# Attention query feature-map finish moved from the Vector engine to GpSimd, with stage-one step order and the stage boundary waits rearranged

A Trainium2 kernel in raw Bass, reviewed for correctness before it was run.

## The reference

~~~python
import numpy as np
import jax
import jax.numpy as jnp
def _softmax(x, axis=-1):
    return jax.nn.softmax(x, axis=axis)
def _gelu(x):
    return jax.nn.gelu(x, approximate=True)
def _silu(x):
    return jax.nn.silu(x)
def _sigmoid(x):
    return jax.nn.sigmoid(x)
def _layernorm(x, axis=-1, eps=1e-05):
    m = jnp.mean(x, axis=axis, keepdims=True)
    v = jnp.var(x, axis=axis, keepdims=True)
    return (x - m) / jnp.sqrt(v + eps)
def _scatter_add(tgt, idx, src, axis=0):
    return tgt.at[idx].add(src)
def _segment_sum(src, seg, n):
    return jax.ops.segment_sum(src, seg, n)
kernel_name = 'mk_seq_preln_d1_jaxref_r4_37a244'
def setup_inputs(seed: int=0):
    np.random.seed(seed)
    _w = jnp.asarray
    def _L0_attn_setup():
        import jax, jax.numpy as jnp
        import numpy as np
        EPS = 1e-06
        def _feature_map(x):
            return jax.nn.elu(x) + 1.0
        key = jax.random.key(seed)
        ks = jax.random.split(key, 4)
        B, L, C = (4, 2048, 256)
        s = 1.0 / np.sqrt(C)
        x = jax.random.normal(ks[0], (B, L, C), dtype=jnp.float32)
        Wq = jax.random.normal(ks[1], (C, C), dtype=jnp.float32) * s
        Wk = jax.random.normal(ks[2], (C, C), dtype=jnp.float32) * s
        Wv = jax.random.normal(ks[3], (C, C), dtype=jnp.float32) * s
        bq = jnp.zeros((C,), jnp.float32)
        bk = jnp.zeros((C,), jnp.float32)
        bv = jnp.zeros((C,), jnp.float32)
        return {'x': x, 'Wq': Wq, 'bq': bq, 'Wk': Wk, 'bk': bk, 'Wv': Wv, 'bv': bv}
    _L0_attn_in = _L0_attn_setup()
    def _L0_ffn_setup():
        import jax, jax.numpy as jnp
        import numpy as np
        D_MODEL = 256
        NUM_EXPERTS = 8
        HIDDEN = 1024
        TOP_K = 2
        key = jax.random.key(seed)
        ks = jax.random.split(key, 6)
        x = jax.random.normal(ks[0], (2, 256, D_MODEL), dtype=jnp.float32)
        gate_w = jax.random.normal(ks[1], (NUM_EXPERTS, D_MODEL), dtype=jnp.float32) * (1.0 / np.sqrt(D_MODEL))
        w1 = jax.random.normal(ks[2], (NUM_EXPERTS, HIDDEN, D_MODEL), dtype=jnp.float32) * (1.0 / np.sqrt(D_MODEL))
        b1 = jax.random.normal(ks[3], (NUM_EXPERTS, HIDDEN), dtype=jnp.float32) * 0.01
        w2 = jax.random.normal(ks[4], (NUM_EXPERTS, D_MODEL, HIDDEN), dtype=jnp.float32) * (1.0 / np.sqrt(HIDDEN))
        b2 = jax.random.normal(ks[5], (NUM_EXPERTS, D_MODEL), dtype=jnp.float32) * 0.01
        return {'x': x, 'gate_w': gate_w, 'w1': w1, 'b1': b1, 'w2': w2, 'b2': b2}
    _L0_ffn_in = _L0_ffn_setup()
    _d = {'L0_attn_x': _L0_attn_in['x'], 'L0_attn_Wq': _L0_attn_in['Wq'], 'L0_attn_bq': _L0_attn_in['bq'], 'L0_attn_Wk': _L0_attn_in['Wk'], 'L0_attn_bk': _L0_attn_in['bk'], 'L0_attn_Wv': _L0_attn_in['Wv'], 'L0_attn_bv': _L0_attn_in['bv'], 'L0_ffn_gate_w': _L0_ffn_in['gate_w'], 'L0_ffn_w1': _L0_ffn_in['w1'], 'L0_ffn_b1': _L0_ffn_in['b1'], 'L0_ffn_w2': _L0_ffn_in['w2'], 'L0_ffn_b2': _L0_ffn_in['b2']}
    _x0 = _d['L0_attn_x']
    _d['L0_attn_x'] = jax.random.normal(jax.random.fold_in(jax.random.key(seed), 1), (1, 4096, 256), dtype=_x0.dtype)
    del _x0
    return _d
def reference(L0_attn_x, L0_attn_Wq, L0_attn_bq, L0_attn_Wk, L0_attn_bk, L0_attn_Wv, L0_attn_bv, L0_ffn_gate_w, L0_ffn_w1, L0_ffn_b1, L0_ffn_w2, L0_ffn_b2):
    def _L0_attn_ref(x, Wq, bq, Wk, bk, Wv, bv):
        import jax, jax.numpy as jnp
        import numpy as np
        EPS = 1e-06
        def _feature_map(x):
            return jax.nn.elu(x) + 1.0
        B, L, C = x.shape
        H = 8
        D = C // H
        q = x @ Wq + bq
        k = x @ Wk + bk
        v = x @ Wv + bv
        q = q.reshape(B, L, H, D)
        k = k.reshape(B, L, H, D)
        v = v.reshape(B, L, H, D)
        Q = _feature_map(q)
        K = _feature_map(k)
        v_len = jnp.asarray(L, v.dtype)
        v_scaled = v / v_len
        KV = jnp.einsum('nshd,nshv->nhdv', K, v_scaled)
        Z = 1.0 / (jnp.einsum('nlhd,nhd->nlh', Q, K.sum(axis=1)) + EPS)
        out = jnp.einsum('nlhd,nhdv,nlh->nlhv', Q, KV, Z) * v_len
        return out.reshape(B, L, C)
    def _L0_ffn_ref(x, gate_w, w1, b1, w2, b2):
        import jax, jax.numpy as jnp
        import numpy as np
        D_MODEL = 256
        NUM_EXPERTS = 8
        HIDDEN = 1024
        TOP_K = 2
        B, S, D = x.shape
        xf = x.reshape(-1, D)
        T = xf.shape[0]
        gate_logits = xf @ gate_w.T
        gate_probs = jax.nn.softmax(gate_logits, axis=-1)
        topk_scores, topk_idx = jax.lax.top_k(gate_probs, TOP_K)
        topk_scores = topk_scores / jnp.sum(topk_scores, axis=-1, keepdims=True)
        combine = jnp.zeros((T, NUM_EXPERTS), dtype=x.dtype)
        combine = combine.at[jnp.arange(T)[:, None], topk_idx].set(topk_scores)
        h = jax.nn.relu(jnp.einsum('td,ehd->teh', xf, w1) + b1)
        expert_out = jnp.einsum('teh,edh->ted', h, w2) + b2
        out = jnp.einsum('ted,te->td', expert_out, combine)
        return out.reshape(B, S, D)
    x = L0_attn_x
    x = x + _L0_attn_ref(_layernorm(x, axis=-1), L0_attn_Wq, L0_attn_bq, L0_attn_Wk, L0_attn_bk, L0_attn_Wv, L0_attn_bv)
    x = x + _L0_ffn_ref(_layernorm(x, axis=-1), L0_ffn_gate_w, L0_ffn_w1, L0_ffn_b1, L0_ffn_w2, L0_ffn_b2)
    return x
_drawn_inputs = setup_inputs
def setup_inputs(seed=0):
    import zlib
    import numpy as np
    out = dict(_drawn_inputs(seed))
    spreads = {'L0_attn_bq': (0.0, 0.8), 'L0_attn_bk': (0.0, 0.8), 'L0_attn_bv': (0.0, 0.1)}
    factors = {'L0_attn_Wq': 2.801, 'L0_ffn_b1': 8.0, 'L0_ffn_b2': 8.0}
    for name, (base, spread) in spreads.items():
        noise = np.random.default_rng([zlib.crc32(name.encode()), seed]).standard_normal(out[name].shape)
        drawn = base * np.exp(spread * noise) if base else spread * noise
        out[name] = jnp.asarray(drawn.astype(out[name].dtype))
    for name, factor in factors.items():
        out[name] = (out[name] * factor).astype(out[name].dtype)
    return out
~~~

## The kernel before

This version passed the check below.

Parts that the change does not touch are left out, as marked.

~~~python
from contextlib import ExitStack
import concourse.bass as bass
from concourse import mybir
ALU = mybir.AluOpType
ACT = mybir.ActivationFunctionType
AX = mybir.AxisListType
F32 = mybir.dt.float32
F16 = mybir.dt.float16
I32 = mybir.dt.int32
RMAX = bass.bass_isa.ReduceOp.max
P = 128
GT = 4
LN_EPS = 1e-5
ATT_EPS = 1e-6
ZBOUND = 16.0
ZSCALE = 1024.0
TOP = 2.0 ** 14
TINY = 1e-12
def dyn(i, n=1):
    return bass.DynSlice(i, n)
def early(number, count):
    return isinstance(number, int) and number < count
def staged(eng, n, steps, turn=2, alike=None):
    alike = alike or n
    lags = max(lag for _, lag in steps)
    def slot(i, u, number=None):
        for f, lag in steps:
            if number is None or lag <= number < n + lag:
# ... lines 29 to 37 left out
def attention_moe(nc, x, wq, bq, wk, bk, wv, bv, gate_w, w1, b1, w2, b2, out):
    T, C = x.shape
    E = gate_w.shape[2]
    HC = b1.shape[2]
    CC = C // P
    NH = 8
    D = C // NH
    HB = P // D
    NG = T // (GT * P)
    TS = 2 * P
    PAIRS, SINGLES = 2 * T // TS, E
    NT = PAIRS + SINGLES
    CAP = T + P
    ROW = C + 16
    COMB, TOK = C, C + E
    assert PAIRS % 4 == 0
    RING = 4
    VW = D + 1
    NHC = HB * VW
    PIECE = HC * C
    assert 2 * E == 2 * NG and NG % 2 == 0
    scratch = nc.dram_tensor("rows_by_expert", [E * CAP + TS, ROW], I32, kind="Internal").ap()
    qt_dram = nc.dram_tensor("q_transposed", [NG, P, CC * GT * P], F32, kind="Internal").ap()
    x_v = x.rearrange("(g p j) c -> g p (j c)", p=P, j=GT)
    out_v = out.rearrange("(g p j) c -> g p (j c)", p=P, j=GT)
    with ExitStack() as ctx:
        def sb(name, shape, dt=F32, scope=ctx):
            return scope.enter_context(nc.sbuf_tensor(name, shape, dt))
        def sem(name):
            return ctx.enter_context(nc.semaphore(name))
        ps = ctx.enter_context(nc.psum_tensor("ps", [P, 8, 512], F32))
# ... lines 69 to 151 left out
        idx = sb("idx", [P, 2, 2, GT], I32, scope=s12)
        past = [sb(f"past{k}", [1, n, E + 2], scope=s12) for k, n in enumerate((PAIRS, SINGLES))]
        here = [sb(f"here{k}", [1, n, E + 1], scope=s12) for k, n in enumerate((PAIRS, SINGLES))]
        where = [sb(f"where{k}", [1, 2, n], scope=s12) for k, n in enumerate((PAIRS, SINGLES))]
# ... lines 156 to 167 left out
        names = """consts kv_ones pad_out spare_out b2_in
            stats1 aggr1 rstd1 z1 zt_psum zt_sb q_psum q_act q_done kv_psum kv_biased k_act k_done kv_sum
            kvbd wabs wabs_all wscale_s wscale whi wlo
            num_psum dens rdens att x2_done stats2 aggr2 rstd2 z2_done z2t_psum z2t_sb row_data
            logit_psum gate_steps gap_exp rank_psum placed pl_steps
            h_steps h_scales b1_all tab_steps tab_p tab_s tables pads_out
            l1_psum hx_done hi_done lo_done l2_psum yu_done yv_done y_done added""".split()
        s = {n: sem(n) for n in names}
        (consts, kv_ones, pad_out, spare_out, b2_in,
         stats1, aggr1, rstd1, z1, zt_psum, zt_sb, q_psum, q_act, q_done, kv_psum, kv_biased, k_act,
         k_done, kv_sum, kvbd, wabs, wabs_all, wscale_s, wscale, whi, wlo,
         num_psum, dens, rdens, att, x2_done, stats2, aggr2, rstd2, z2_done, z2t_psum, z2t_sb,
         row_data, logit_psum, gate_steps, gap_exp, rank_psum, placed, pl_steps,
         h_steps, h_scales, b1_all, tab_steps, tab_p, tab_s, tables, pads_out,
         l1_psum, hx_done, hi_done, lo_done, l2_psum, yu_done, yv_done, y_done, added) = (s[n] for n in names)
        params_in = sem("params_in")
        x_in = [sem("x_in0"), sem("x_in1")]
        w_in = [sem("w_in0"), sem("w_in1")]
        qt_out = [sem("qt_out0"), sem("qt_out1")]
        qt_in = [sem("qt_in0"), sem("qt_in1")]
        x2_out = [sem("x2_out0"), sem("x2_out1")]
        scattered = [sem("scattered0"), sem("scattered1")]
        rows_in = [sem(f"rows_in{u}") for u in range(RING)]
        zhi, zlo, zin_psum, zin_sb, meta_done = (sem(n) for n in ("zhi", "zlo", "zin_psum", "zin_sb", "meta_done"))
        NPARAM = 8
        NCONST = 9
        pool_go, dve_go = sem("pool_go"), sem("dve_go")
        RSTEPS = 12
        GS, GAP_AT = 19, 11
        ctx.enter_context(nc.allow_low_precision(reason="row numbers, summed in float32 into int32, are exact"))
        def halves(j):
            return 1 if isinstance(j, int) and j >= PAIRS else 2
# ... lines 200 to 210 left out
        def _(sp):
# ... lines 212 to 227 left out
            sp.dma_start(scratch[E * CAP:E * CAP + TS].rearrange("(p s) r -> p s r", p=P),
                         pad[:].unsqueeze(1).broadcast_to([P, TS // P, ROW])).then_inc(spare_out, 16)
            def load_x(i, u):
                if not early(i, 1):
                    sp.wait_ge(z1, GT * (2 * i + u - 1))
# ... lines 233 to 235 left out
            def load2(i, u):
# ... lines 237 to 243 left out
                sp.wait_ge(qt_out[u], 16 * H2)
                if not early(i, 1):
                    sp.wait_ge(num_psum, GT * (g - 1))
                sp.dma_start(qt[:, u].rearrange("p c n -> p (c n)"),
                             qt_dram[dyn(g)].rearrange("a p n -> p (a n)")).then_inc(qt_in[u], 16)
            def store_q(i, u):
                if isinstance(i, int) and 2 * i + u == NG - 1:
                    load2(0, 0)
                sp.wait_ge(q_done, CC * (2 * i + u + 1))
                sp.dma_start(qt_dram[dyn(2 * i + u)].rearrange("a p n -> p (a n)"),
                             qt[:, u].rearrange("p c n -> p (c n)")).then_inc(qt_out[u], 16)
            def load_w1(i, u):
                if not early(i, 1):
                    sp.wait_ge(wlo, 2 * i + u - 1)
                    load_w(i, u)
            staged(sp, NG, [(load_x, 0), (store_q, 3), (load_w1, 1)])
            def load_w2(i, u):
                sp.wait_ge(wlo, NG + 2 * i + u - 1)
                load_w(i + H2, u)
            def store_x2(i, u):
                sp.wait_ge(x2_done, 2 * i + u + 1)
                sp.dma_start(out_v[dyn(2 * i + u)].rearrange("a p n -> p (a n)"),
                             x2[:, u].rearrange("p j c -> p (j c)")).then_inc(x2_out[u], 16)
            staged(sp, NG, [(lambda i, u: None if early(2 * i + u, 1) else load2(i, u), 0),
                            (store_x2, 2), (load_w2, 1)])
            sp.wait_ge(tab_steps, 1)
            for e in range(E):
                r = sp.value_load(pad_row[0:1, e:e + 1], min_val=0, max_val=E * CAP - P)
                sp.dma_start(scratch[dyn(r, P)], pad[:]).then_inc(pads_out, 16)
            sp.wait_ge(tables, 1)
            sp.wait_ge(spare_out, 16)
# ... lines 275 to 277 left out
            def load_rows(i, u):
# ... lines 279 to 287 left out
                H = halves(j)
                sp.dma_start(rin[:, u, 0:H].rearrange("p h r -> p (h r)"),
                             scratch[dyn(r, H * P)].rearrange("(p h) r -> p (h r)", p=P)).then_inc(rows_in[u], 16)
            staged(sp, NT, [(load_rows, 0)], turn=RING, alike=PAIRS)
        @block.gpsimd
        def _(pool):
# ... lines 294 to 297 left out
            g.memset(kv[:].rearrange("p j h w -> p (j h) w")[:, :, D:VW], 1.0).then_inc(kv_ones, 1)
            pool.wait_ge(consts, 3)
            g.affine_select(out=ident[:], in_=ident[:], compare_op=ALU.not_equal, fill=1.0, base=0,
                            pattern=[[-1, P]], channel_multiplier=1).then_inc(consts, 1)
# ... lines 302 to 307 left out
            g.iota(tok_ids[:], pattern=[[GT * P, NG], [1, GT]], base=0, channel_multiplier=GT).then_inc(pad_out, 1)
            def all_max(n, u):
                pool.wait_ge(wabs, n + 1)
                if not early(n, 2):
                    pool.wait_ge(wscale, n - 1)
                pool.sem_inc(pool_go, 1)
                g.partition_all_reduce(amr[:, u:u + 1], am[:, u:u + 1], P, RMAX).then_inc(wabs_all, 1)
            def low_half(e, n, kind):
                pool.wait_ge(whi, 2 * (n + 1))
                if kind == 0:
                    hi, lo = w1s[:, dyn(e), 0].rearrange("p a m n -> p (a m n)"), w1s[:, dyn(e), 1].rearrange("p a m n -> p (a m n)")
                    g.tensor_tensor(lo, stage[:, 0], hi, ALU.subtract).then_inc(wlo, 1)
                else:
                    hi = w2s[:, dyn(e), :, 0].rearrange("p a h c -> p (a h) c")
                    lo = w2s[:, dyn(e), :, 1].rearrange("p a h c -> p (a h) c")
                    g.tensor_tensor(lo, stage[:, 1].rearrange("p (h c) -> p h c", h=HC), hi,
                                    ALU.subtract).then_inc(wlo, 1)
            staged(pool, NG, [(lambda i, u: all_max(2 * i + u, u), 0), (lambda i, u: low_half(i, 2 * i + u, u), 1)])
            pool.wait_ge(h_steps, 1)
            g.partition_all_reduce(b1maxr[:], b1max[:], P, RMAX).then_inc(b1_all, 1)
            def scatter(i, u):
                n = 2 * i + u
                pool.wait_ge(placed, n + 1)
                pool.wait_ge(row_data, 2 * (n + 1))
                pool.sem_inc(pool_go, 1)
                for j in range(GT):
                    for k in range(2):
                        g.indirect_dma_start(
                            out=scratch, out_offset=bass.IndirectOffsetOnAxis(ap=idx[:, u, k, j:j + 1], axis=0),
                            in_=rows[:, u, j], in_offset=None).then_inc(scattered[u], 16)
            def low_and_scatter(i, u):
                last = isinstance(i, int) and 2 * i + u == NG - 1
                if last:
                    scatter(i, u)
                low_half(i + NG // 2, NG + 2 * i + u, u)
                if not last:
                    scatter(i, u)
            staged(pool, NG, [(lambda i, u: all_max(NG + 2 * i + u, u), 0), (low_and_scatter, 1)])
            for u in range(2):
                pool.wait_ge(x2_out[u], 8 * NG)
            def add_rows(i, u):
                j = RING * i + u
                for h in range(halves(j)):
                    n = granules(j) + h
                    pool.wait_ge(y_done, n + 1)
                    if not early(n, 1):
                        pool.wait_ge(added, 16 * n)
                    pool.sem_inc(pool_go, 1)
                    g.indirect_dma_start(
                        out=out, out_offset=bass.IndirectOffsetOnAxis(ap=meta[:, u, h, E:E + 1], axis=0),
                        in_=y[:, u % 2, h], in_offset=None, bounds_check=T - 1, oob_is_err=False,
                        compute_op=ALU.add).then_inc(added, 16)
            staged(pool, NT, [(add_rows, 0)], turn=RING, alike=PAIRS)
            pool.wait_ge(added, 16 * granules(NT))
        @block.scalar
        def _(act):
# ... lines 364 to 390 left out
            def q_chunk(i, u, f):
# ... lines 392 to 394 left out
                act.wait_ge(q_psum, CC * g + f + 1)
                a.activation(qt[:, u, f], ps[:, 6 + f], ACT.Exp, bias=bq_sb[:, f:f + 1]).then_inc(q_act, 1)
                if not early(g, 1):
                    act.wait_ge(q_done, CC * (g - 1) + f + 1)
                a.activation(qrelu[:, f], ps[:, 6 + f], ACT.Relu, bias=bq_sb[:, f:f + 1]).then_inc(q_act, 1)
            def kq_side(i, u):
                k_tile(i, u, 0)
# ... lines 402 to 430 left out
            def hi_part(i, u):
                j = RING * i + u
                W = halves(j) * P
# ... lines 434 to 438 left out
            def zin_copy(i, u):
                j = RING * i + u
                W = halves(j) * P
# ... lines 442 to 447 left out
            def split_hi(i, u):
                j = RING * i + u
                H = halves(j)
# ... lines 451 to 454 left out
            def meta_copy(i, u):
                j = RING * i + u
                H = halves(j)
# ... lines 458 to 479 left out
        def _(dve):
            v = nc.vector
            def chain(semaphore, base, on=True):
                count = [0]
                def step(op, *args):
# ... lines 485 to 495 left out
            def w_abs(n, kind, i):
# ... lines 497 to 499 left out
                v.tensor_reduce(am[:, kind:kind + 1], stage[:, kind], AX.X, ALU.max,
                                apply_absolute_value=True).then_inc(wabs, 1)
            def w_scale(w, e, n, kind, k):
                top = wmax[:, dyn(e), kind]
                col = slice(kind, kind + 1)
                if k == 0:
                    dve.wait_ge(wabs_all, n + 1)
                    w(v.tensor_scalar, top, amr[:, col], TINY, None, ALU.max)
                elif k == 1:
                    w(v.tensor_scalar, wt[:, col].bitcast(I32), top.bitcast(I32), 23, 23,
                      ALU.logical_shift_right, ALU.logical_shift_left)
                elif k == 2:
                    w(v.tensor_scalar, winv[:, dyn(e), kind], wt[:, col], 1.0 / TOP, None, ALU.mult)
                elif k == 3:
                    w(v.tensor_scalar, am[:, col], wt[:, col], 1.0 / TOP, None, ALU.mult)
                else:
                    dve.wait_ge(wscale_s, 4 * (n + 1))
# ... lines 517 to 521 left out
            def aggregates(n, stats, done):
                dve.wait_ge(stats, GT * (n + 1))
                dve.sem_inc(dve_go, 1)
                for j in range(GT):
                    v.bn_aggr(mv[:, j], st[:, j]).then_inc(done, 1)
            def root(r, k, scale):
                if k == 0:
                    r(v.tensor_scalar, ve[:], mv[:, :, 1], LN_EPS, 1.0 / scale ** 2, ALU.add, ALU.mult)
                elif k == 1:
                    r(v.tensor_scalar, half[:], ve[:].bitcast(I32), 1, None, ALU.logical_shift_right)
                elif k == 2:
                    r(v.tensor_scalar, rstd[:].bitcast(I32), half[:], -1.0, float(0x5F3759DF), ALU.mult, ALU.add)
                elif k % 3 == 0:
                    r(v.tensor_tensor, nt[:, 0], rstd[:], ve[:], ALU.mult)
                elif k % 3 == 1:
                    r(v.scalar_tensor_tensor, nt[:, 1], nt[:, 0], -0.5, rstd[:], ALU.mult, ALU.mult)
                else:
                    r(v.scalar_tensor_tensor, rstd[:], nt[:, 1], 1.5, rstd[:], ALU.add, ALU.mult)
            def normalise(dst, src, j, done):
                v.tensor_scalar(dst[:, j], src[:, j], mv[:, j, 0:1], rstd[:, j:j + 1],
                                ALU.subtract, ALU.mult).then_inc(done, 1)
            def slot1(i, u, norm=True, kv_on=True, q_on=True):
                g = 2 * i + u
                ib, ub = (i, 0) if u else (i - 1, 1)
                b = g - 1
                r, _ = chain(rstd1, RSTEPS * g, norm)
                w, _ = chain(wscale_s, 4 * b, kv_on)
                def bias(j):
                    if kv_on:
                        n = GT * b + j
                        dve.wait_ge(kv_psum, n + 1)
                        if not early(b, 1):
                            dve.wait_ge(kv_sum, n - GT + 1)
                        v.tensor_tensor(kv[:, j, :, 0:D], ps[:, 4 + j % 2].rearrange("p (h d) -> p h d", d=D),
                                        bkv_sb[:], ALU.add).then_inc(kv_biased, 1)
                def k_fin(j):
                    if kv_on:
                        dve.wait_ge(k_act, 2 * (GT * b + j + 1))
                        v.scalar_tensor_tensor(kf[:, j], kexp[:, j % 2], 1.0, kf[:, j],
                                               ALU.min, ALU.add).then_inc(k_done, 1)
                def q_fin(group, par, f):
                    dve.wait_ge(q_act, 2 * (CC * group + f + 1))
                    v.scalar_tensor_tensor(qt[:, par, f], qt[:, par, f], 1.0, qrelu[:, f],
                                           ALU.min, ALU.add).then_inc(q_done, 1)
                if norm:
                    dve.wait_ge(x_in[u], 16 * (i + 1))
                    for j in range(GT):
                        statistics(xr[:, u], j, stats1)
                    if not early(g, 1):
                        dve.wait_ge(z1, GT * g)
                    aggregates(g, stats1, aggr1)
                bias(0)
                if q_on:
                    q_fin(g - 2, u, 1)
                if norm:
                    dve.wait_ge(aggr1, GT * (g + 1))
                for k in range(4):
                    root(r, k, 1.0)
                    if kv_on:
                        w_scale(w, ib, b, ub, k)
                bias(1)
                k_fin(0)
                if kv_on:
                    w_scale(w, ib, b, ub, 4)
                for k in range(4, 7):
                    root(r, k, 1.0)
                bias(2)
                k_fin(1)
                for k in range(7, RSTEPS):
                    root(r, k, 1.0)
                if norm:
                    dve.wait_ge(rstd1, RSTEPS * (g + 1))
                    if not early(g, 1):
                        dve.wait_ge(zt_psum, g)
                    normalise(z, xr[:, u], 0, z1)
                    normalise(z, xr[:, u], 1, z1)
                bias(3)
                k_fin(2)
                if norm:
                    normalise(z, xr[:, u], 2, z1)
                    normalise(z, xr[:, u], 3, z1)
                k_fin(3)
                if norm:
                    w_abs(g, u, i)
                if kv_on:
                    q_fin(b, ub, 0)
            v.memset(ends[:], 0.0)
            v.memset(origin[:], float(E * CAP))
            v.tensor_copy(ident16[:], ident[:])
            v.tensor_copy(rev[:], rev_i[:])
            v.tensor_copy(base[:], base_i[:])
            v.tensor_copy(start_row[:], base_i[:])
            v.tensor_copy(tile_no[:], tiles_i[:])
            v.tensor_scalar(low[:], low_i[:], 0, None, ALU.is_ge)
            slot1(0, 0, kv_on=False, q_on=False)
            dve.wait_ge(params_in, 16 * NPARAM)
            dve.wait_ge(kv_ones, 2)
            v.tensor_reduce(b1max[:], b1_sb[:], AX.X, ALU.max, apply_absolute_value=True).then_inc(h_steps, 1)
            for k in range(1, 4):
                slot1(k // 2, k % 2, q_on=k > 1)
            with dve.Fori(2, NG // 2) as i:
                slot1(i, 0)
                slot1(i, 1)
            slot1(NG // 2, 0, norm=False)
            slot1(NG // 2, 1, norm=False, kv_on=False)
            dve.wait_ge(kv_sum, GT * NG)
            for f in range(CC):
                for h in range(HB):
                    v.tensor_copy(kv_bd[h * D:(h + 1) * D, f, h * VW:(h + 1) * VW],
                                  ps[h * D:(h + 1) * D, 2 + f, h * VW:(h + 1) * VW]).then_inc(kvbd, 1)
            dve.wait_ge(q_done, CC * NG)
            for kind in range(2):
                v.memset(past[kind][:], 0.0)
            v.memset(msum[:].bitcast(I32), 0).then_inc(kv_ones, 1)
            v.memset(rows[:, :, :, TOK + 1:ROW].rearrange("p b j w -> p (b j) w"), 0).then_inc(kv_ones, 1)
            dve.wait_ge(kv_ones, 4)
            def wide(ap):
                return ap.unsqueeze(2).broadcast_to([P, GT, E])
            def slot2(i, u, attend=True, gate=True):
                g = 2 * i + u
                ib, ub = (i, 0) if u else (i - 1, 1)
                b = g - 1
                r, _ = chain(rstd2, (RSTEPS + 1) * g, attend)
                c, count = chain(gate_steps, GS * b, gate)
                w, _ = chain(wscale_s, 4 * (NG + g), attend)
                lg = ps[:, 2, 0:GT * E].rearrange("p (j e) -> p j e", e=E)
                m1, m2 = chosen[:, 0], chosen[:, 1]
                nd = ps[:, 4:4 + GT, 0:NH * VW].rearrange("p j (h w) -> p j h w", w=VW)
# ... lines 650 to 653 left out
                if attend:
                    if not early(g, 1):
                        dve.wait_ge(att, GT * g)
                    dve.wait_ge(num_psum, GT * (g + 1))
                    v.tensor_scalar(den[:], nd[:, :, :, D], ATT_EPS, None, ALU.add).then_inc(dens, 1)
                    dve.wait_ge(dens, g + 1)
                    v.reciprocal(rden[:], den[:]).then_inc(rdens, 1)
# ... lines 661 to 665 left out
                if attend:
                    dve.wait_ge(att, GT * (g + 1))
                    dve.wait_ge(x_in[u], 16 * (NG // 2 + i + 1))
                    v.tensor_tensor(x2[:, u], x2[:, u], xr[:, u], ALU.add).then_inc(x2_done, 1)
                if attend:
                    w_abs(NG + g, u, NG // 2 + i)
# ... lines 672 to 674 left out
                if gate:
                    dve.wait_ge(logit_psum, b + 1)
                    v.tensor_copy(rows[:, ub, :, TOK], tok_ids[:, dyn(b)].rearrange("p a j -> p (a j)")).then_inc(row_data, 1)
                c(v.tensor_reduce, mx[:, 0], lg, AX.X, ALU.max)
                if attend:
# ... lines 680 to 715 left out
                if gate:
                    dve.wait_ge(gap_exp, b + 1)
                c(v.tensor_scalar, wts[:, 2], wts[:, 1], 1.0, None, ALU.add)
                if attend:
                    w_scale(w, i + NG // 2, NG + g, u, 3)
# ... lines 721 to 728 left out
                ranks = ps[:, 3, 0:(GT + 1) * E].rearrange("p (j e) -> p j e", e=E)
                c(v.tensor_tensor, pos[:], ranks[:, 0:GT], base[:].unsqueeze(1).broadcast_to([P, GT, E]), ALU.add)
                v.tensor_tensor(rows[:, ub].bitcast(F32)[:, :, COMB:COMB + E], cb[:, 0], cb[:, 1],
                                ALU.add).then_inc(row_data, 1)
                c(v.tensor_tensor, base[:], base[:], ranks[:, GT], ALU.add)
                assert count[0] == GS
                v.tensor_tensor(pos2[:], chosen[:], pos[:].unsqueeze(1).broadcast_to([P, 2, GT, E]),
                                ALU.mult).then_inc(pl_steps, 1)
                if not early(ib, 1):
                    dve.wait_ge(scattered[ub], 16 * 2 * GT * ib)
                dve.wait_ge(pl_steps, b + 1)
                v.tensor_reduce(idx[:, ub], pos2[:], AX.X, ALU.add).then_inc(placed, 1)
                dve.wait_ge(gate_steps, GS * (b + 1))
            for k in range(4):
                slot2(k // 2, k % 2, gate=k > 0)
            with dve.Fori(2, NG // 2) as i:
                slot2(i, 0)
                slot2(i, 1)
            dve.wait_ge(b1_all, 1)
            dve.wait_ge(wscale, 2 * NG)
            step, _ = chain(h_scales, 0)
            step(v.scalar_tensor_tensor, htmp[:, 0], wmax[:, :, 0], float(C) ** 0.5 * ZBOUND, b1maxr[:], ALU.mult, ALU.add)
            step(v.tensor_scalar, htmp[:, 1].bitcast(I32), htmp[:, 0].bitcast(I32), 23, 23,
                                 ALU.logical_shift_right, ALU.logical_shift_left)
            step(v.tensor_scalar, hinv[:], htmp[:, 1], 1.0 / TOP, None, ALU.mult)
            step(v.reciprocal, hscale[:], hinv[:])
            step(v.scalar_tensor_tensor, l1_scale[:], hscale[:], 1.0 / ZSCALE, winv[:, :, 0], ALU.mult, ALU.mult)
            step(v.tensor_tensor, y_scale[:], hinv[:], winv[:, :, 1], ALU.mult)
            step(v.tensor_tensor, b1s[:], b1_sb[:], hscale[:].unsqueeze(2).broadcast_to([P, E, HC]), ALU.mult)
            slot2(NG // 2, 0, attend=False)
            step, count = chain(tab_steps, 0)
            step(v.tensor_copy, pad_row[:], base[0:1])
            step(v.tensor_tensor, counts[:, 0], base[0:1], start_row[0:1], ALU.subtract)
            step(v.tensor_scalar, cnt_i[:, 0], counts[:, 0], float(P - 1), None, ALU.add)
            step(v.tensor_scalar, cnt_i[:, 1], cnt_i[:, 0], P.bit_length() - 1, None, ALU.logical_shift_right)
            step(v.tensor_scalar, cnt_i[:, 2], cnt_i[:, 0], TS.bit_length() - 1, None, ALU.logical_shift_right)
            step(v.tensor_copy, counts[:, 1:3], cnt_i[:, 1:3])
            step(v.tensor_tensor, ends3[:], low[:], counts[:, 2].unsqueeze(1).broadcast_to([1, E, E]), ALU.mult)
            step(v.tensor_reduce, ends[:, 0, 1:], ends3[:], AX.X, ALU.add)
            step(v.tensor_scalar, ends[:, 0, 1:], ends[:, 0, 1:], float(PAIRS), None, ALU.min)
            step(v.tensor_tensor, counts[:, 3], ends[:, 0, 1:], ends[:, 0, 0:E], ALU.subtract)
            step(v.scalar_tensor_tensor, nsingle[:], counts[:, 3], -2.0, counts[:, 1], ALU.mult, ALU.add)
            step(v.tensor_tensor, ends3[:], low[:], nsingle[:].unsqueeze(1).broadcast_to([1, E, E]), ALU.mult)
            step(v.tensor_reduce, ends[:, 1, 1:], ends3[:], AX.X, ALU.add)
            step(v.scalar_tensor_tensor, origin[:, 0, 0:E], ends[:, 0, 0:E], -float(TS), start_row[0:1], ALU.mult, ALU.add)
            step(v.scalar_tensor_tensor, origin[:, 1, 0:E], counts[:, 3], float(TS), start_row[0:1], ALU.mult, ALU.add)
            step(v.scalar_tensor_tensor, origin[:, 1, 0:E], ends[:, 1, 0:E], -float(P), origin[:, 1, 0:E], ALU.mult, ALU.add)
            dve.wait_ge(tab_steps, count[0])
            kinds = []
# ... lines 778 to 780 left out
            for kind, n, _, step in kinds:
                step(v.tensor_tensor, past[kind][:, :, 0:E + 1], tile_no[:, 0:n].unsqueeze(2).broadcast_to([1, n, E + 1]),
                     ends[:, kind].unsqueeze(1).broadcast_to([1, n, E + 1]), ALU.is_ge)
            for kind, n, _, step in kinds:
# ... lines 785 to 802 left out
            def y_part(i, u, h, e):
# ... lines 804 to 809 left out
                v.scalar_tensor_tensor(yu[:, h], ps[:, 4 + h, 0:C], y_scale[:, dyn(e)],
                                       b2_sb[:, dyn(e)].rearrange("p a c -> p (a c)"), ALU.mult, ALU.add).then_inc(yu_done, 1)
                dve.wait_ge(yu_done, n + 1)
                v.scalar_tensor_tensor(yv[:, h], ps[:, 4 + h, C:2 * C], y_scale[:, dyn(e)], yu[:, h],
                                       ALU.mult, ALU.add).then_inc(yv_done, 1)
            def hidden(i, u):
                j = RING * i + u
                W = halves(j) * P
                e = expert_of(dve, "dve", j)
                def scaled(k):
# ... lines 820 to 822 left out
                    v.scalar_tensor_tensor(
                        hx[:, k, :, 0:W], ps[:, k].rearrange("p (h n) -> p h n", h=2)[:, :, 0:W], l1_scale[:, dyn(e)],
                        b1s[:, dyn(e), 2 * k:2 * k + 2].rearrange("p a h -> p (a h)").unsqueeze(2).broadcast_to([P, 2, W]),
                        ALU.mult, ALU.add).then_inc(hx_done, 1)
                def lo_part(k):
                    dve.wait_ge(hi_done, 4 * j + k + 1)
# ... lines 829 to 840 left out
            def split_lo(i, u):
                j = RING * i + u
                H = halves(j)
# ... lines 844 to 862 left out
        def _(pe):
            t = nc.tensor
            pe.wait_ge(consts, NCONST)
            def keep_warm(rhs, bank, number):
                for _ in range(number):
# ... lines 868 to 870 left out
            def turn(src, i, u, ready, psum_read, done):
                g = 2 * i + u
                pe.wait_ge(ready, GT * (g + 1))
                if not early(g, 1):
                    pe.wait_ge(psum_read, g)
                for c in range(CC):
                    for j in range(GT):
                        ins = t.transpose(ps[:, c, j * P:(j + 1) * P], src[:, j, c * P:(c + 1) * P], ident[:])
                ins.then_inc(done, 1)
            def project(i, u, part):
                g = 2 * i + u
                if early(g, 1):
                    pe.wait_ge(params_in, 16 * NPARAM)
                if part == 0:
                    pe.wait_ge(zt_sb, g + 1)
                head = early(g, 1)
                tail = isinstance(g, int) and g == NG - 1
                def proj(j):
                    n = GT * g + j
                    if not early(n, 2):
                        pe.wait_ge(kv_biased, n - 1)
                    for c in range(CC):
                        ins = t.matmul(ps[:, 4 + j % 2], zT[:, u, c, j * P:(j + 1) * P],
                                       wkv_sb[:, c].rearrange("p k n -> p (k n)"), start=(c == 0), stop=(c == CC - 1))
                    ins.then_inc(kv_psum, 1)
                def add_kv(j):
                    pe.wait_ge(k_done, GT * g + j + 1)
                    for f in range(CC):
                        ins = t.matmul(ps[:, 2 + f, 0:NHC], kf[:, j, f * P:(f + 1) * P],
# ... lines 900 to 902 left out
                def q_chunk(f):
                    if not head:
                        pe.wait_ge(q_act, 2 * (CC * (g - 1) + f + 1))
                    for c in range(CC):
                        ins = t.matmul(ps[:, 6 + f], wq_sb[:, c, f * P:(f + 1) * P], zT[:, u, c],
                                       start=(c == 0), stop=(c == CC - 1))
                    ins.then_inc(q_psum, 1)
                if part == 0:
                    proj(0)
                    proj(1)
                    proj(2)
                    add_kv(0)
                    proj(3)
                    add_kv(1)
                    q_chunk(0)
                    add_kv(2)
                else:
                    add_kv(3)
                    q_chunk(1)
            staged(pe, NG, [(lambda i, u: project(i, u, 0), 1), (lambda i, u: turn(z, i, u, z1, zt_sb, zt_psum), 0),
                            (lambda i, u: project(i, u, 1), 1)])
            pe.wait_ge(kvbd, CC * HB)
            def numerators(i, u):
                g = 2 * i + u
                pe.wait_ge(qt_in[u], 16 * (i + 1))
                for j in range(GT):
                    if not early(g, 1):
                        pe.wait_ge(att, GT * (g - 1) + j + 1)
                    for f in range(CC):
                        ins = t.matmul(ps[:, 4 + j, f * NHC:(f + 1) * NHC], qt[:, u, f, j * P:(j + 1) * P],
                                       kv_bd[:, f], start=True, stop=True)
                    ins.then_inc(num_psum, 1)
            def logits(i, u):
                g = 2 * i + u
                pe.wait_ge(z2t_sb, g + 1)
                if not early(g, 1):
                    pe.wait_ge(gate_steps, GS * (g - 1) + 6)
                for j in range(GT):
                    for c in range(CC):
# ... lines 942 to 944 left out
            def rank(i, u):
                g = 2 * i + u
                pe.wait_ge(gate_steps, GS * g + GAP_AT + 2)
                t.matmul(ps[:, 3, 0:(GT + 1) * E], tri[:], msum[:].rearrange("p j e -> p (j e)"), start=True, stop=False)
                for j in range(GT):
                    ins = t.matmul(ps[:, 3, (j + 1) * E:(GT + 1) * E].rearrange("p (k e) -> p k e", e=E), ones[:],
                                   msum[:, j].unsqueeze(1).broadcast_to([P, GT - j, E]),
                                   start=False, stop=(j == GT - 1))
                ins.then_inc(rank_psum, 1)
            staged(pe, NG, [(lambda i, u: turn(rows[:, u].bitcast(F32), i, u, z2_done, z2t_sb, z2t_psum), 2), (logits, 2),
                            (numerators, 0), (rank, 2)])
            pe.wait_ge(tables, 1)
            for j in range(PAIRS, NT):
                expert_of(pe, "pe", j)
            keep_warm(w1s[:, 0, 0, 0:4].rearrange("p m n -> p (m n)"), 7, 9)
            def layer1(i, u):
                j = RING * i + u
                W = halves(j) * P
                e = expert_of(pe, "pe", j)
                if early(j, 1):
                    pe.wait_ge(wlo, 2 * NG)
                pe.wait_ge(zin_sb, j + 1)
                for k in range(4):
                    if not early(j, 1):
                        pe.wait_ge(hx_done, 4 * (j - 1) + k + 1)
                    for h in range(2):
                        n = 0
# ... lines 972 to 979 left out
            def layer2(i, u):
                j = RING * i + u
                e = expert_of(pe, "pe", j)
                if not early(j, 1):
                    pe.wait_ge(yv_done, granules(j))
                for c in range(HC):
                    if c % 2 == 0:
                        pe.wait_ge(lo_done, 4 * j + c // 2 + 1)
                    both = w2s[:, dyn(e), c].rearrange("p a k n -> p (a k n)")
                    high = w2s[:, dyn(e), c, 0].rearrange("p a n -> p (a n)")
# ... lines 990 to 995 left out
            def turn_rows(i, u):
                pe.wait_ge(zlo, RING * i + u + 1)
                j = RING * i + u
                if not early(j, 2):
                    pe.wait_ge(zin_sb, RING * i + u - 1)
                for c in range(2 * CC):
                    for h in range(halves(j)):
# ... lines 1003 to 1006 left out
def kernel(**inputs):
# ... lines 1008 to 1012 left out
    B, L, C = a["L0_attn_x"].shape
    E, HID, _ = a["L0_ffn_w1"].shape
# ... lines 1015 to 1030 left out
    args = [nc.dram_tensor(k, v.shape, _mybir.dt.from_np(v.dtype), kind="ExternalInput").ap()
            for k, v in arrays.items()]
    out = nc.dram_tensor("out", (B * L, C), _mybir.dt.float32, kind="ExternalOutput").ap()
# ... lines 1034 to 1037 left out
~~~

## The change

The change takes the last step of the query feature map, min(exp, 1) + relu, off the busy Vector engine and gives it to GpSimd as a `tensor_scalar` followed by a `tensor_tensor`, joined by a new semaphore `q_min`. The sync, GpSimd and Vector step lists are reordered so that weight loads, low halves and `k_fin(0)` are issued sooner. The Vector engine no longer drains the queries before stage two, so the tensor engine waits on `q_act` itself. The `past` clearing, with its `q_done` wait, moves behind the stage-two loop.

~~~diff
--- before.py
+++ after.py
@@ -180,8 +180,9 @@
          row_data, logit_psum, gate_steps, gap_exp, rank_psum, placed, pl_steps,
          h_steps, h_scales, b1_all, tab_steps, tab_p, tab_s, tables, pads_out,
          l1_psum, hx_done, hi_done, lo_done, l2_psum, yu_done, yv_done, y_done, added) = (s[n] for n in names)
         params_in = sem("params_in")
+        q_min = sem("q_min")
         x_in = [sem("x_in0"), sem("x_in1")]
         w_in = [sem("w_in0"), sem("w_in1")]
         qt_out = [sem("qt_out0"), sem("qt_out1")]
         qt_in = [sem("qt_in0"), sem("qt_in1")]
@@ -255,9 +256,9 @@
             def load_w1(i, u):
                 if not early(i, 1):
                     sp.wait_ge(wlo, 2 * i + u - 1)
                     load_w(i, u)
-            staged(sp, NG, [(load_x, 0), (store_q, 3), (load_w1, 1)])
+            staged(sp, NG, [(load_x, 0), (load_w1, 1), (store_q, 3)])
             def load_w2(i, u):
                 sp.wait_ge(wlo, NG + 2 * i + u - 1)
                 load_w(i + H2, u)
             def store_x2(i, u):
@@ -321,9 +322,18 @@
                     hi = w2s[:, dyn(e), :, 0].rearrange("p a h c -> p (a h) c")
                     lo = w2s[:, dyn(e), :, 1].rearrange("p a h c -> p (a h) c")
                     g.tensor_tensor(lo, stage[:, 1].rearrange("p (h c) -> p h c", h=HC), hi,
                                     ALU.subtract).then_inc(wlo, 1)
-            staged(pool, NG, [(lambda i, u: all_max(2 * i + u, u), 0), (lambda i, u: low_half(i, 2 * i + u, u), 1)])
+            def q_fin(i, u):
+                for f in range(CC):
+                    pool.wait_ge(q_act, 2 * (CC * (2 * i + u) + f + 1))
+                    pool.sem_inc(pool_go, 1)
+                    g.tensor_scalar(qt[:, u, f], qt[:, u, f], 1.0, None, ALU.min).then_inc(q_min, 1)
+                for f in range(CC):
+                    pool.wait_ge(q_min, CC * (2 * i + u) + f + 1)
+                    g.tensor_tensor(qt[:, u, f], qt[:, u, f], qrelu[:, f], ALU.add).then_inc(q_done, 1)
+            staged(pool, NG, [(lambda i, u: low_half(i, 2 * i + u, u), 1), (lambda i, u: all_max(2 * i + u, u), 0),
+                              (q_fin, 1)])
             pool.wait_ge(h_steps, 1)
             g.partition_all_reduce(b1maxr[:], b1max[:], P, RMAX).then_inc(b1_all, 1)
             def scatter(i, u):
                 n = 2 * i + u
@@ -539,9 +549,9 @@
                     r(v.scalar_tensor_tensor, rstd[:], nt[:, 1], 1.5, rstd[:], ALU.add, ALU.mult)
             def normalise(dst, src, j, done):
                 v.tensor_scalar(dst[:, j], src[:, j], mv[:, j, 0:1], rstd[:, j:j + 1],
                                 ALU.subtract, ALU.mult).then_inc(done, 1)
-            def slot1(i, u, norm=True, kv_on=True, q_on=True):
+            def slot1(i, u, norm=True, kv_on=True):
                 g = 2 * i + u
                 ib, ub = (i, 0) if u else (i - 1, 1)
                 b = g - 1
                 r, _ = chain(rstd1, RSTEPS * g, norm)
@@ -558,30 +568,24 @@
                     if kv_on:
                         dve.wait_ge(k_act, 2 * (GT * b + j + 1))
                         v.scalar_tensor_tensor(kf[:, j], kexp[:, j % 2], 1.0, kf[:, j],
                                                ALU.min, ALU.add).then_inc(k_done, 1)
-                def q_fin(group, par, f):
-                    dve.wait_ge(q_act, 2 * (CC * group + f + 1))
-                    v.scalar_tensor_tensor(qt[:, par, f], qt[:, par, f], 1.0, qrelu[:, f],
-                                           ALU.min, ALU.add).then_inc(q_done, 1)
                 if norm:
                     dve.wait_ge(x_in[u], 16 * (i + 1))
                     for j in range(GT):
                         statistics(xr[:, u], j, stats1)
                     if not early(g, 1):
                         dve.wait_ge(z1, GT * g)
                     aggregates(g, stats1, aggr1)
                 bias(0)
-                if q_on:
-                    q_fin(g - 2, u, 1)
                 if norm:
                     dve.wait_ge(aggr1, GT * (g + 1))
                 for k in range(4):
                     root(r, k, 1.0)
                     if kv_on:
                         w_scale(w, ib, b, ub, k)
+                k_fin(0)
                 bias(1)
-                k_fin(0)
                 if kv_on:
                     w_scale(w, ib, b, ub, 4)
                 for k in range(4, 7):
                     root(r, k, 1.0)
@@ -602,37 +606,31 @@
                     normalise(z, xr[:, u], 3, z1)
                 k_fin(3)
                 if norm:
                     w_abs(g, u, i)
-                if kv_on:
-                    q_fin(b, ub, 0)
             v.memset(ends[:], 0.0)
             v.memset(origin[:], float(E * CAP))
             v.tensor_copy(ident16[:], ident[:])
             v.tensor_copy(rev[:], rev_i[:])
             v.tensor_copy(base[:], base_i[:])
             v.tensor_copy(start_row[:], base_i[:])
             v.tensor_copy(tile_no[:], tiles_i[:])
             v.tensor_scalar(low[:], low_i[:], 0, None, ALU.is_ge)
-            slot1(0, 0, kv_on=False, q_on=False)
+            slot1(0, 0, kv_on=False)
             dve.wait_ge(params_in, 16 * NPARAM)
             dve.wait_ge(kv_ones, 2)
             v.tensor_reduce(b1max[:], b1_sb[:], AX.X, ALU.max, apply_absolute_value=True).then_inc(h_steps, 1)
             for k in range(1, 4):
-                slot1(k // 2, k % 2, q_on=k > 1)
+                slot1(k // 2, k % 2)
             with dve.Fori(2, NG // 2) as i:
                 slot1(i, 0)
                 slot1(i, 1)
             slot1(NG // 2, 0, norm=False)
-            slot1(NG // 2, 1, norm=False, kv_on=False)
             dve.wait_ge(kv_sum, GT * NG)
             for f in range(CC):
                 for h in range(HB):
                     v.tensor_copy(kv_bd[h * D:(h + 1) * D, f, h * VW:(h + 1) * VW],
                                   ps[h * D:(h + 1) * D, 2 + f, h * VW:(h + 1) * VW]).then_inc(kvbd, 1)
-            dve.wait_ge(q_done, CC * NG)
-            for kind in range(2):
-                v.memset(past[kind][:], 0.0)
             v.memset(msum[:].bitcast(I32), 0).then_inc(kv_ones, 1)
             v.memset(rows[:, :, :, TOK + 1:ROW].rearrange("p b j w -> p (b j) w"), 0).then_inc(kv_ones, 1)
             dve.wait_ge(kv_ones, 4)
             def wide(ap):
@@ -743,8 +741,11 @@
                 slot2(k // 2, k % 2, gate=k > 0)
             with dve.Fori(2, NG // 2) as i:
                 slot2(i, 0)
                 slot2(i, 1)
+            dve.wait_ge(q_done, CC * NG)
+            for kind in range(2):
+                v.memset(past[kind][:], 0.0)
             dve.wait_ge(b1_all, 1)
             dve.wait_ge(wscale, 2 * NG)
             step, _ = chain(h_scales, 0)
             step(v.scalar_tensor_tensor, htmp[:, 0], wmax[:, :, 0], float(C) ** 0.5 * ZBOUND, b1maxr[:], ALU.mult, ALU.add)
@@ -921,8 +922,9 @@
                     q_chunk(1)
             staged(pe, NG, [(lambda i, u: project(i, u, 0), 1), (lambda i, u: turn(z, i, u, z1, zt_sb, zt_psum), 0),
                             (lambda i, u: project(i, u, 1), 1)])
             pe.wait_ge(kvbd, CC * HB)
+            pe.wait_ge(q_act, 2 * CC * NG)
             def numerators(i, u):
                 g = 2 * i + u
                 pe.wait_ge(qt_in[u], 16 * (i + 1))
                 for j in range(GT):
~~~

## The check

The check is the build for the chip, then a run in the instruction-level simulator with its race detector on. The run must end, and the outputs must be finite and agree with the reference within bounds. The ways it can end:

A. it passes
B. a data race: two accesses to the same memory (SBUF, PSUM or DRAM) that nothing orders, a PSUM bank conflict among them
C. a semaphore race: a wait that different increments can meet, or an increment or clear that is not ordered with a wait and can change what the wait sees
D. deadlock or hang: instructions wait on each other for ever, whether the build finds the cycle, the simulator stops, or the run times out
E. NaN or inf turns up in an output or on the way
F. wrong values: finite, but they differ from the reference by more than the check allows
G. a read of memory that was never written or still holds another tile's data, or an access out of bounds
H. the build refuses the kernel: no space, an operand or instruction that the hardware rules do not allow, or a check of the builder such as low-precision accumulation
I. the chip stops the program with an error

## The review, before the run

Sizes: NG = 8, CC = 2, GT = 4. Stage one handles one group per slot. In slot k GpSimd runs `low_half(k-1)`, `all_max(k)`, `q_fin(k-1)`.

**Counts.** `q_act` gains 2 per chunk, 32 in all. `q_fin` waits for `2 * (CC * (2 * i + u) + f + 1)`, which reaches 32 at the last chunk. `q_min` and `q_done` each gain 2 per group, in the order f = 0, 1. `store_q`, the ScalarE wait `CC * (g - 1) + f + 1` and the Vector wait `CC * NG` = 16 still match.

**qt and qrelu.**
- GpSimd reads both after `q_act`. Its add waits on `q_min`, so the read-after-write between its own instructions is covered.
- ScalarE rewrites `qrelu[:, f]` only after the previous group's `q_done`.
- The store waits for both adds.
- Reuse of `qt[:, u]` by the exp should hang on `qt_out`. That line is not shown, but the change does not touch it.

**Deadlock.**
- ScalarE's relu of group g now needs GpSimd slot g to finish. That needs `whi` for g-1 and `wabs` for g.
- `wabs` comes from the end of Vector `slot1(g)`, which needs the k tiles of g-1. `whi(g-1)` needs `wscale` from the middle of the same slot.
- With the split at lag 1 on ScalarE, which matches `low_half` and `load_w1`, everything points backwards.
- `w_scale(g-1)` in `slot1(g)` needs `all_max(g-1)`, which precedes `q_fin(g-2)` on GpSimd.
- On sync, `load_w1(k-1)` ahead of `store_q(k-3)` waits for `low_half(k-3)`, also earlier. Of the stores, `load2(0, 0)` needs only the even ones.

**`k_fin(0)` before `bias(1)`.** `k_fin(0)` needs ScalarE's first k tile, and `kq_side` begins with that tile. Nothing visible makes it depend on `bias(1)`.

**Removed slot.** `slot1(NG // 2, 1, norm=False, kv_on=False)` had only the last `q_fin` left to do, so dropping it loses no work.

**PSUM banks 6 and 7.** `numerators` writes `ps[:, 4 + j]`, which covers the query banks. The old order ran through the Vector engine's `q_fin` and then `kvbd`. The new `pe.wait_ge(q_act, 2 * CC * NG)` waits for 32, so ScalarE's reads have ended.

**`past`.** It is first used by the table steps. The memset now follows `q_done` = 16. Later Vector instructions increment `gate_steps` and `tab_steps`, and those are waited on before `past` is written again.

**Least trusted place: the stage boundary.**
- The Vector engine now reaches `v.memset(msum[:]...)`, `v.memset(rows...)` and the first writes of `slot2(0, 0)` with nothing ordering them after GpSimd's `q_fin(7)`. `kv_sum` does not cover `q_fin(7)`.
- The tensor engine's `q_chunk(1)` of group 7 comes after `add_kv(3)`, so it is not covered for the two memsets either.
- If `rows` or `msum` shares bytes with `qrelu` or `wq_sb`, or `x2[:, 0]` with `qrelu`, that is a race.
- From `slot2(0, 1)` on, `num_psum` → `qt_in[1]` → `qt_out[1]` → `q_done` restores order, so `idx` is safe.
- `kv_bd` was already written ahead of the old `q_done` wait, so it probably shares nothing with the query buffers.
- The allocation lines are not shown. The wait travelled with `past` alone, and the bank 6/7 order was replaced explicitly. Both suggest that the two memsets share no bytes with the query buffers.

**Operands and numerics.** The GpSimd operands are SBUF tiles only; the Trainium skill's PSUM page bars that engine from PSUM. The arithmetic is the same min and add. One extra semaphore is well inside the budget.

Chances: A 0.62, B 0.24, C 0.02, D 0.06, E 0.01, F 0.02, G 0.01, H 0.02, I 0.00.

Forecast: A

## The result

The version passed the check.

## An earlier try

An earlier version of this change failed with a data race:

~~~text
PsumBankConflict: PSUM bank conflict (core 0): PE WRITE(ps) and the earlier Activation READ(ps) both use PSUM bank 6, partitions 0-31, and nothing orders them: the earlier instruction is Activation instruction #119 and engine PE is only synchronized with Activation instructions through #117. Two engines may not access one 2048-byte PSUM bank within the same 32-partition quadrant at the same time, reads included and whether or not their bytes overlap (here partitions 0-127 on Activation and 0-127 on PE): the bank is one single-ported RAM per partition and the hardware does not arbitrate. On trn2 the NEFF runs to completion and NRT reports TRAINIUM_NC_ERROR_TYPE_PSUM_COLLISION (NRT_EXEC_COMPLETED_WITH_ERR, code 1004), a colliding read can return corrupted data and a colliding Activation or DVE write is mostly dropped; measured for every pairing of a PE write, an Activation read or write and a DVE read or write in one block, clean across quadrants and across banks. Order the two with a semaphore wait, or put them on different banks. (neuron-cc's scheduler fences such pairs, in a pass concourse does not run; Tile serializes the accesses to each PSUM bank.)
[cut]
~~~

From that version to this one:

~~~diff
--- before.py
+++ after.py
@@ -251,19 +251,19 @@
                 if isinstance(i, int) and 2 * i + u == NG - 1:
                     load2(0, 0)
                 sp.wait_ge(q_done, CC * (2 * i + u + 1))
                 sp.dma_start(qt_dram[dyn(2 * i + u)].rearrange("a p n -> p (a n)"),
                              qt[:, u].rearrange("p c n -> p (c n)")).then_inc(qt_out[u], 16)
             def load_w1(i, u):
                 if not early(i, 1):
                     sp.wait_ge(wlo, 2 * i + u - 1)
                     load_w(i, u)
-            staged(sp, NG, [(load_x, 0), (store_q, 3), (load_w1, 1)])
+            staged(sp, NG, [(load_x, 0), (load_w1, 1), (store_q, 3)])
             def load_w2(i, u):
                 sp.wait_ge(wlo, NG + 2 * i + u - 1)
                 load_w(i + H2, u)
             def store_x2(i, u):
                 sp.wait_ge(x2_done, 2 * i + u + 1)
                 sp.dma_start(out_v[dyn(2 * i + u)].rearrange("a p n -> p (a n)"),
                              x2[:, u].rearrange("p j c -> p (j c)")).then_inc(x2_out[u], 16)
             staged(sp, NG, [(lambda i, u: None if early(2 * i + u, 1) else load2(i, u), 0),
                             (store_x2, 2), (load_w2, 1)])
@@ -320,18 +320,19 @@
                     g.tensor_tensor(lo, stage[:, 0], hi, ALU.subtract).then_inc(wlo, 1)
                 else:
                     hi = w2s[:, dyn(e), :, 0].rearrange("p a h c -> p (a h) c")
                     lo = w2s[:, dyn(e), :, 1].rearrange("p a h c -> p (a h) c")
                     g.tensor_tensor(lo, stage[:, 1].rearrange("p (h c) -> p h c", h=HC), hi,
                                     ALU.subtract).then_inc(wlo, 1)
             def q_fin(i, u):
                 for f in range(CC):
                     pool.wait_ge(q_act, 2 * (CC * (2 * i + u) + f + 1))
+                    pool.sem_inc(pool_go, 1)
                     g.tensor_scalar(qt[:, u, f], qt[:, u, f], 1.0, None, ALU.min).then_inc(q_min, 1)
                 for f in range(CC):
                     pool.wait_ge(q_min, CC * (2 * i + u) + f + 1)
                     g.tensor_tensor(qt[:, u, f], qt[:, u, f], qrelu[:, f], ALU.add).then_inc(q_done, 1)
             staged(pool, NG, [(lambda i, u: low_half(i, 2 * i + u, u), 1), (lambda i, u: all_max(2 * i + u, u), 0),
                               (q_fin, 1)])
             pool.wait_ge(h_steps, 1)
             g.partition_all_reduce(b1maxr[:], b1max[:], P, RMAX).then_inc(b1_all, 1)
             def scatter(i, u):
@@ -916,18 +917,19 @@
                     add_kv(1)
                     q_chunk(0)
                     add_kv(2)
                 else:
                     add_kv(3)
                     q_chunk(1)
             staged(pe, NG, [(lambda i, u: project(i, u, 0), 1), (lambda i, u: turn(z, i, u, z1, zt_sb, zt_psum), 0),
                             (lambda i, u: project(i, u, 1), 1)])
             pe.wait_ge(kvbd, CC * HB)
+            pe.wait_ge(q_act, 2 * CC * NG)
             def numerators(i, u):
                 g = 2 * i + u
                 pe.wait_ge(qt_in[u], 16 * (i + 1))
                 for j in range(GT):
                     if not early(g, 1):
                         pe.wait_ge(att, GT * (g - 1) + j + 1)
                     for f in range(CC):
                         ins = t.matmul(ps[:, 4 + j, f * NHC:(f + 1) * NHC], qt[:, u, f, j * P:(j + 1) * P],
                                        kv_bd[:, f], start=True, stop=True)
~~~

## Which parts matter

Each of these was run through the same check:

- the change without its part at lines 325 to 543 (from `staged(pool, NG, [(lambda i, u: all_max(2 * i + u, u), 0), (lambda i, `) of the kernel before: deadlocked ("DeadlockException: Deadlock detected! / simulate(): machine quiescent with 6 timeline(s) still parked — deadlock: /   core 0 I-1288: parked on SemWait { wait: SyncWait { sync_type: semaphore, id: 113, ant_name: Some("q_done"), wait_mode: sem_ge_imm, wait_value: Some(1), wait_reg: None }, receive_overhead_ns: 8 }")
- the change without its part at lines 632 to 925 (from `dve.wait_ge(q_done, CC * NG)`) of the kernel before: failed with a data race ("PsumBankConflict: PSUM bank conflict (core 0): PE WRITE(ps) and the earlier Activation READ(ps) both use PSUM bank 6, partitions 0-31, and nothing orders them: the earlier instruction is Activation instruction #119 and engine PE is only synchronized with Activation instructions through #117. Two engines may not access one 2048-byte PSUM bank within the same 32-partition quadrant at the same time, reads included and whether or not their bytes overlap (here partitions 0-127 on Activation and 0-127 on PE): the bank is one single-ported RAM per partition and")

## Why

**Banks 6 and 7 at the stage boundary.** This is the place the runs decide. In stage one ScalarE reads `ps[:, 6 + f]` twice per query chunk, once for the exp and once for the relu. In stage two the tensor engine writes `ps[:, 4 + j, ...]` in `numerators`, so j = 2 and j = 3 land on banks 6 and 7.

In the kernel before, the order came through the Vector engine. `slot1(NG // 2, 1, ...)` has g = 9, so its `q_fin(g - 2, u, 1)` finished group 7, chunk 1, and waited for `q_act` at 2 * (14 + 1 + 1) = 32. The `kvbd` copies followed in program order, and the tensor engine waited on `kvbd`. The slot before it ran `q_fin(b, ub, 0)` for chunk 0 of group 7, which waited for 30. With both calls gone from the Vector engine, `kvbd` no longer follows a `q_act` wait for the last query reads.

`qt_in[0]` does not help for group 0 either. `store_q` issues `load2(0, 0)` ahead of its own `q_done` wait in the last group.

The new line `pe.wait_ge(q_act, 2 * CC * NG)` waits for 32, which is every exp and relu of 8 groups of 2 chunks. Two runs bear this out, though neither left out this line alone:
- The earlier try already had the `q_done` wait moved but lacked this line, and failed with a conflict on bank 6 between a tensor-engine write and a ScalarE read.
- The run without the part at 632 to 925 kept the new sync order and the `pool_go` increment, had the Vector `q_done` wait back in its old place after the `kvbd` copies, lacked this line, and failed with the same message.

Only this wait is missing from both, so the other two differences from the earlier try are not enough to cure it. A wait for 30 would leave the last chunk's reads of bank 7 uncounted (not run).

**The only producer of `q_done`.** GpSimd's `q_fin` increments it twice per group, 16 in all, which matches the Vector wait `CC * NG`. The run without the part at 325 to 543 has no `q_fin` on either engine and deadlocks on `q_done` with wait value 1. That value matches ScalarE's `CC * (g - 1) + f + 1` at g = 1, f = 0. That wait stands between the exp and the relu of the chunk, and no instruction in that variant can release it. The run shows the producer is needed; it does not test the order of the three GpSimd steps.

**`qt` and `qrelu`.** GpSimd starts after both ScalarE writes of a chunk, by its `q_act` wait. Its add waits on `q_min` for the clamped value. The next relu into `qrelu[:, f]` waits for the previous group's add, and `store_q` waits for both chunks. Without the `q_min` wait the add would have no stated order after the clamp (not run).

**Circular waits.** Within a slot, GpSimd needs `whi` of the previous group, `wabs` of the current one, `wscale` from two groups back and `q_act` of the previous one. The Vector slot that supplies `wabs` no longer touches the query buffers, and what its `w_scale` needs from GpSimd, in the printed lines, is an `all_max` from an earlier slot. The run ended, so no cycle closes at these sizes.

**What is not settled.** The sync reordering and `pool.sem_inc(pool_go, 1)` were never removed alone, so their need is open. The Vector engine writes `msum`, `rows` and early `x2` before any printed wait on the last `q_fin`. The pass shows these do not collide with the query buffers, but no printed line says whether that comes from allocation or from left-out waits.

## On a chip

The Trainium skill's PSUM page says an overlap on one bank and quadrant raises a collision error and can corrupt reads, so the new `q_act` wait matters on a chip as much as in the simulator. No chip run is shown. Whether GpSimd finishes the queries fast enough to be worth the move is also open, since the skill's GPSIMD page measures its two-input add at about half the Vector engine's rate.

## The review in hindsight

The forecast was right. The deciding step was the bank 6/7 paragraph: "The old order ran through the Vector engine's `q_fin` and then `kvbd`. The new `pe.wait_ge(q_act, 2 * CC * NG)` waits for 32". That is the hazard that stopped the earlier try and the run with lines 632 to 925 left out, and the review named the line that closes it.

One step is right but narrow. "`slot1(NG // 2, 1, norm=False, kv_on=False)` had only the last `q_fin` left to do, so dropping it loses no work" counts the work but not the order that slot carried. That slot's `q_act` wait was what put the last query reads ahead of `kvbd`. The review recovered this in the next paragraph.

The place it trusted least, SBUF sharing at the stage boundary, proved harmless in the run. It was left as a chance rather than closed by a line. The added `pool.sem_inc(pool_go, 1)`, which the earlier try lacked, was not discussed.

## What to carry to other kernels

When a step moves from one engine to another, list the orders that its old waits gave to later instructions of the old engine, and to engines that wait on those. Here a Vector wait had also kept the tensor engine off two PSUM banks, and moving the step without a replacement wait failed twice. Check each PSUM bank by bank number across a phase change, reads included, and check that the next writer is ordered after the last access of every engine that used the bank, by its own wait or through another engine's.
